# A change to a kernel

A Trainium2 kernel in Tile. Each change is traced through the code before it is run; then its result is given, and at the end why.

## The inputs

The reference program's inputs, by name, type and shape:

~~~text
x: float32 [8, 256, 256]
ctx_1024: float32 [8, 256, 256]
L0_attn_Wq: float32 [6, 256, 256]
L0_attn_bq: float32 [6, 256]
L0_attn_Wk: float32 [6, 256, 256]
L0_attn_bk: float32 [6, 256]
L0_attn_Wv: float32 [6, 256, 256]
L0_attn_bv: float32 [6, 256]
L0_attn_Wo: float32 [6, 256, 256]
L0_attn_bo: float32 [6, 256]
L0_attn_g1: float32 [6, 256]
L0_attn_be1: float32 [6, 256]
L0_attn_W1: float32 [6, 256, 1024]
L0_attn_b1: float32 [6, 1024]
L0_attn_W2: float32 [6, 1024, 256]
L0_attn_b2: float32 [6, 256]
L0_attn_g2: float32 [6, 256]
L0_attn_be2: float32 [6, 256]
L0_attn_gf: float32 [256]
L0_attn_bf: float32 [256]
L0_xattn_wq1: float32 [16, 16, 16]
L0_xattn_wk1: float32 [16, 16, 16]
L0_xattn_wq2: float32 [16, 16, 16]
L0_xattn_wk2: float32 [16, 16, 16]
L0_xattn_wv: float32 [16, 16, 16]
L0_xattn_wo: float32 [256, 256]
L0_xattn_gain: float32 []
L0_ffn_cn_w1: float32 [256, 256]
L0_ffn_cn_b1: float32 [256]
L0_ffn_cn_w2: float32 [256, 128]
L0_ffn_cn_b2: float32 [128]
L0_ffn_cn_w3: float32 [128, 64]
L0_ffn_cn_b3: float32 [64]
L0_ffn_cn_w4: float32 [64, 1]
L0_ffn_cn_b4: float32 [1]
L0_ffn_gc_w1: float32 [256, 128]
L0_ffn_gc_b1: float32 [128]
L0_ffn_gc_w2: float32 [128, 64]
L0_ffn_gc_b2: float32 [64]
L0_ffn_gc_w3: float32 [64, 1]
L0_ffn_gc_b3: float32 [1]
L0_ffn_adaptive_range: float32 [1]
~~~

## The kernel

This version passes the check below.

~~~python
import heapq
from contextlib import ExitStack
import concourse.bass as bass
import concourse.tile as tile
from concourse import mybir
from concourse.masks import make_identity
from concourse._compat import with_exitstack
F32 = mybir.dt.float32
F32R = mybir.dt.float32r
I32 = mybir.dt.int32
AF = mybir.ActivationFunctionType
ALU = mybir.AluOpType
AX = mybir.AxisListType
PSUM = bass.MemoryType.PSUM
DRAM = bass.MemoryType.DRAM
NB = 8
NLAY = 6
P = 128
GROUPS = ((0, 1, 2, 3), (4, 5, 6, 7))
T_Q = (0.0, 0.8)
T_S = (1.1, 0.9)
T_W = (2.3, 0.3)
T_F = (2.7, 1.0)
T_U = (0.8, 1.0)
T_FF = 1.0
def run_tasks(tasks):
    heap = [(t0, n, t0, ln, mk, None) for n, (t0, ln, mk) in enumerate(tasks)]
    heapq.heapify(heap)
    while heap:
        t, n, t0, ln, mk, g = heapq.heappop(heap)
        if g is None:
            g = mk()
            if g is None:
                continue
        try:
            f = next(g)
        except StopIteration:
            continue
        heapq.heappush(heap, (t0 + ln * f, n, t0, ln, mk, g))
@with_exitstack
def decoder_kernel(ctx: ExitStack, tc: tile.TileContext, A, out, nlay=NLAY, groups=GROUPS):
    nc = tc.nc
    pe, act, dve, pool, sp = nc.tensor, nc.scalar, nc.vector, nc.gpsimd, nc.sync
    cpool = ctx.enter_context(tc.tile_pool(name="const", bufs=1))
    sbp = ctx.enter_context(tc.tile_pool(name="sb", bufs=1))
    psp = ctx.enter_context(tc.tile_pool(name="ps", bufs=1, space=PSUM))
    drp = ctx.enter_context(tc.tile_pool(name="dr", bufs=1, space=DRAM))
    def C(name, shape, dt=F32):
        return cpool.tile(list(shape), dt, name=name)
    def S(tag, shape, dt=F32, bufs=1):
        return sbp.tile(list(shape), dt, tag=tag, name=tag, bufs=bufs)
    def T2(tag, bufs, dt=F32):
        return S(tag, [P, 2, 256], dt, bufs)
    PSB = {"q": 2, "f": 2, "a": 2, "av": 1, "u": 1}
    def PS(tag="q"):
        return psp.tile([P, 2, 256], F32, tag=tag, name="p_" + tag, bufs=PSB[tag])
    def mm3(o, w, x, start=True, stop=True):
        n = 3 * len(w)
        i = 0
        for (wh, wl), (xh, xl) in zip(w, x):
            for l, r in ((wh, xh), (wh, xl), (wl, xh)):
                pe.matmul(o, lhsT=l, rhs=r, start=start and i == 0, stop=stop and i == n - 1)
                i += 1
    def half(t):
        return slice(t * P, (t + 1) * P)
    xr = [C(f"xr{b}", [P, 2, 256]) for b in range(NB)]
    x_in = A["x"].rearrange("b (t p) d -> b p t d", p=P)
    out_v = out.rearrange("b (t p) d -> b p t d", p=P)
    sp.dma_start(out=xr[groups[0][0]], in_=x_in[groups[0][0]])
    ident = C("ident", [P, P])
    make_identity(nc, ident)
    maskT = C("maskT", [P, P])
    pool.memset(maskT, 1.0)
    pool.affine_select(maskT, maskT, [[-1, P]], ALU.is_ge, 0.0, base=0, channel_multiplier=1)
    maskT = maskT.unsqueeze(1).to_broadcast([P, 2, P])
    onesr = C("onesr", [P, P], F32R)
    pool.memset(onesr.bitcast(F32), 1.0)
    npass = nlay * len(groups)
    W = {}
    raws = {}
    def wload(kind, w, j=0):
        if w >= npass:
            return
        l = w % nlay
        r = T2("wraw", 2)
        if kind == "o":
            v = A["L0_attn_Wo"][l].rearrange("(g q c m) n -> q c m g n", q=2, c=2, m=16)
            for q in range(2):
                for c in range(2):
                    sp.dma_start(out=r[c * 64:(c + 1) * 64, q, :], in_=v[q, c])
        elif kind in "qkv":
            sp.dma_start(out=r, in_=A["L0_attn_W" + kind][l].rearrange("(k p) n -> p k n", p=P))
        elif kind == "1":
            sp.dma_start(out=r, in_=A["L0_attn_W1"][l].rearrange("(k p) (j n) -> j p k n", p=P, n=256)[j])
        else:
            sp.dma_start(out=r, in_=A["L0_attn_W2"][l].rearrange("(j k p) n -> j p k n", p=P, k=2)[j])
        raws[kind, w, j] = r
    def wprep(kind, w, j=0):
        if w >= npass:
            return
        r = raws.pop((kind, w, j))
        tag = {"1": "w1", "2": "w2"}.get(kind, "wa")
        h = T2(tag + "h", 4, F32R)
        lo = T2(tag + "l", 4, F32R)
        if kind in "qk":
            rv = r.rearrange("p k (m h d) -> p (k m) d h", m=2, h=8)
            hv = h.rearrange("p k (m d h) -> p (k m) d h", m=2, h=8)
            lv = lo.rearrange("p k (m d h) -> p (k m) d h", m=2, h=8)
        else:
            rv, hv, lv = r, h, lo
        dve.tensor_copy(hv, rv)
        pool.tensor_tensor(lv, rv, hv, ALU.subtract)
        W[kind, w, j] = (h, lo)
    bqk = C("bqk", [P, 2, NLAY, 2])
    nbqk = C("nbqk", [P, 2, NLAY, 2])
    bqk1 = C("bqk1", [P, 2, NLAY, 2])
    bcol = C("bcol", [P, 72])
    rowd = drp.tile([3, NLAY, 2, 256], F32, name="rowd")
    def prep_biases():
        qkraw = T2("hf", 3).rearrange("p a b -> p (a b)")[0:24, 0:P]
        sp.dma_start(out=qkraw[0:12], in_=A["L0_attn_bq"].rearrange("l (c p) -> (l c) p", p=P))
        sp.dma_start(out=qkraw[12:24], in_=A["L0_attn_bk"].rearrange("l (c p) -> (l c) p", p=P))
        qkp = T2("hf", 3).rearrange("p a b -> p (a b)")[0:24, 0:P]
        dve.tensor_copy(qkp.rearrange("r (d h) -> r d h", h=8), qkraw.rearrange("r (h d) -> r d h", h=8))
        pt = PS()
        pe.transpose(pt[:, 0, 0:24], qkp, ident[0:24, 0:24])
        dve.tensor_copy(bqk.rearrange("p a l c -> p (a l c)"), pt[:, 0, 0:24])
        dve.tensor_scalar(nbqk, bqk, -1.0, None, ALU.mult)
        dve.tensor_scalar(bqk1, bqk, 1.0, None, ALU.add)
        craw = T2("hf", 3).rearrange("p a b -> p (a b)")[0:72, 0:P]
        sp.dma_start(out=craw[0:48], in_=A["L0_attn_b1"].rearrange("l (c p) -> (l c) p", p=P))
        sp.dma_start(out=craw[48:60], in_=A["L0_attn_be1"].rearrange("l (c p) -> (l c) p", p=P))
        sp.dma_start(out=craw[60:72], in_=A["L0_attn_be2"].rearrange("l (c p) -> (l c) p", p=P))
        pt = PS()
        pe.transpose(pt[:, 0, 0:72], craw, ident[0:72, 0:72])
        dve.tensor_copy(bcol, pt[:, 0, 0:72])
        ra = T2("hf", 3)[0:18, 0, :]
        rb = T2("hf", 3)[0:18, 0, :]
        pool.memset(rb, 0.0)
        sp.dma_start(out=ra[0:6], in_=A["L0_attn_bv"])
        sp.dma_start(out=ra[6:12], in_=A["L0_attn_bo"])
        sp.dma_start(out=ra[12:18], in_=A["L0_attn_b2"])
        sp.dma_start(out=rb[7:12], in_=A["L0_attn_be2"][0:5])
        sp.dma_start(out=rb[12:18], in_=A["L0_attn_be1"])
        dve.tensor_tensor(ra, ra, rb, ALU.add)
        rh = T2("fh", 2, F32R)[0:18, 0, :]
        rl = T2("fl", 2, F32R)[0:18, 0, :]
        dve.tensor_copy(rh, ra)
        dve.tensor_tensor(rl, ra, rh, ALU.subtract)
        for i, t in enumerate((rh, rl)):
            sp.dma_start(out=rowd.rearrange("s l i n -> i (s l) n")[i], in_=t.bitcast(F32))
    rows, gb = {}, {}
    def rload(w):
        if w >= npass:
            return
        l = w % nlay
        t = S("rows", [66, 256], F32R, bufs=2)
        for s in range(3):
            sp.dma_start(out=t.bitcast(F32)[32 * s:32 * s + 2], in_=rowd[s, l])
        rows[w] = t
        for which in "12":
            t = S("gb" + which, [P, 256], bufs=2)
            sp.dma_start(out=t, in_=A["L0_attn_g" + which][l].unsqueeze(0).to_broadcast([P, 256]))
            gb[which, w] = t.unsqueeze(1).to_broadcast([P, 2, 256])
    def b1col(l, f):
        return bcol[:, l * 8 + f:l * 8 + f + 1]
    def be1col(l, c):
        return bcol[:, 48 + l * 2 + c:49 + l * 2 + c]
    def be2col(l, c):
        return bcol[:, 60 + l * 2 + c:61 + l * 2 + c]
    def rowbias(o, s, w):
        pe.matmul(o, lhsT=onesr[32 * s:32 * s + 2, :], rhs=rows[w][32 * s:32 * s + 2, :], start=False, stop=True)
    def rstd_of(var, n, eps=1e-5):
        v = S("nv", [P, 32], bufs=2)[:, 0:n]
        t = S("nt", [P, 32], bufs=2)[:, 0:n]
        z = S("nz", [P, 32], bufs=3)[:, 0:n]
        dve.tensor_scalar(v, var, eps, None, ALU.add)
        dve.tensor_scalar(t.bitcast(I32), v.bitcast(I32), 1, None, ALU.logical_shift_right)
        dve.tensor_scalar(z.bitcast(I32), t.bitcast(I32), -1, 0x5F3759DF, ALU.mult, ALU.add)
        for _ in range(3):
            dve.tensor_tensor(t, z, z, ALU.mult)
            dve.scalar_tensor_tensor(t, t, -0.5, v, ALU.mult, ALU.mult)
            dve.scalar_tensor_tensor(z, t, 1.5, z, ALU.add, ALU.mult)
        return z
    def normalize(y):
        st = S("bst", [P, 2, 6], bufs=2)
        mv = S("bmv", [P, 2, 2], bufs=2)
        for t in range(2):
            dve.bn_stats(st[:, t, :], y[:, t, :])
        for t in range(2):
            dve.bn_aggr(mv[:, t, :], st[:, t, :])
        z = rstd_of(mv[:, :, 1], 2)
        for t in range(2):
            dve.tensor_scalar(y[:, t, :], y[:, t, :], mv[:, t, 0:1], z[:, t:t + 1], ALU.subtract, ALU.mult)
    def transposed(y, tag="q"):
        pt = PS(tag)
        for t in range(2):
            for c in range(2):
                pe.transpose(pt[:, c, half(t)], y[:, t, half(c)], ident)
        return pt
    def to_T(y, bias, tag="q"):
        pt = transposed(y, tag)
        h = T2("xTh", 2, F32R)
        lo = T2("xTl", 2, F32R)
        if bias is None:
            act.activation(h, pt, AF.Identity)
            dve.tensor_tensor(lo, pt, h, ALU.subtract)
        else:
            for c in range(2):
                act.activation(h[:, c, :], pt[:, c, :], AF.Identity, bias=bias(c))
                dve.scalar_tensor_tensor(lo[:, c, :], pt[:, c, :], bias(c), h[:, c, :], ALU.add, ALU.subtract)
        return h, lo
    st = {}
    stq = [C(f"stq{i}", [P, 8, 256], F32R) for i in range(2)]
    stk = [C(f"stk{i}", [P, 8, 256], F32R) for i in range(2)]
    HB = [(stq[0], stk[0], 0), (stq[0], stk[0], 64), (stq[1], stk[1], 0)]
    HX = [(stq[1], stk[1], 64)]
    vaug = [C(f"vaug{i}", [P, 2, 16, 17]) for i in range(2)]
    for v in vaug:
        pool.memset(v[:, :, :, 16:17], 1.0)
    av_bank = PS("av")
    dve.memset(av_bank, 0.0)
    def stage_q(w, b, k, last):
        l = w % nlay
        tot = 4.4
        done = 0.0
        if l == 0 and k > 0:
            sp.dma_start(out=xr[b], in_=x_in[b])
        xh, xl = to_T(xr[b], None if l == 0 else (lambda c: be2col(l - 1, c)))
        done += 0.25
        yield done / tot
        xs = [(xh[:, c, :], xl[:, c, :]) for c in range(2)]
        hb = [HB[(2 * k + m) % 3] for m in range(2)]
        moves = []
        def move(a, m):
            sk, r0 = hb[m][a], hb[m][2]
            for j in range(3):
                sp.dma_start(out=sk.bitcast(F32)[r0 + 16 * j:r0 + 16 * j + 16], in_=moves[a][j].bitcast(F32)[:, m, :])
        for a, kind in enumerate("qk"):
            wh, wl = W[kind, w, 0]
            ps = PS()
            for m in range(2):
                mm3(ps[:, m, :], [(wh[:, c, half(m)], wl[:, c, half(m)]) for c in range(2)], xs)
                if m == 0:
                    done += 0.65
                    yield done / tot
            e = T2("hf", 3)
            for m in range(2):
                act.activation(e[:, m, :], ps[:, m, :], AF.Relu, scale=-1.0, bias=nbqk[:, a, l, m:m + 1])
            act.activation(e, e, AF.Exp, scale=-1.0)
            for m in range(2):
                dve.scalar_tensor_tensor(e[:, m, :], ps[:, m, :], bqk1[:, a, l, m:m + 1], e[:, m, :], ALU.add, ALU.max)
            h = T2("fh", 2, F32R)
            lo = T2("fl", 2, F32R)
            dve.tensor_copy(h, e)
            pool.tensor_tensor(lo, e, h, ALU.subtract)
            parts = (h, h, lo) if kind == "q" else (lo, h, h)
            moves.append(parts)
            move(a, 0)
            if last:
                wprep(kind, w + 1)
            done += 0.65
            yield done / tot
        wh, wl = W["v", w, 0]
        ps = PS()
        va = vaug[k % 2]
        for t in range(2):
            mm3(ps[:, t, :], [(xh[:, c, half(t)], xl[:, c, half(t)]) for c in range(2)],
                [(wh[:, c, :], wl[:, c, :]) for c in range(2)], stop=False)
            rowbias(ps[:, t, :], 0, w)
            done += 0.75
            if t == 0:
                yield done / tot
        act.copy(va[:, :, :, 0:16], ps.rearrange("p t (h m) -> p t h m", m=16))
        for a in range(2):
            move(a, 1)
        if last:
            wprep("v", w + 1)
        st[b] = dict(hb=hb, v=va)
        yield 1.0
    def stage_s(w, b, k):
        tot = 6.9
        done = 0.0
        d = st[b]
        hb, va = d["hb"], d["v"]
        avs = S("avs", [P, 4, 256])
        pend = []
        o = av_bank
        def av(hg):
            pr = pend[:2]
            del pend[:2]
            for jt in (1, 0):
                for c in range(4):
                    a1, a0 = pr[c // 2]
                    n = 256 if jt else 128
                    pe.matmul(o[32 * c:32 * c + 17, hg % 2, 0:n], lhsT=va[:, jt, 4 * hg + c, :],
                              rhs=(a1 if jt else a0)[:, c % 2, :], start=jt == 1, stop=jt == 0,
                              tile_position=(0, 32 * c))
            if hg % 2 == 1:
                act.copy(avs[:, hg - 1:hg + 1, :], o)
        for pr in range(8):
            p1 = PS("a")
            p0 = PS("a")
            for jt, pp in ((1, p1), (0, p0)):
                for e in range(2):
                    h = 2 * pr + e
                    (tq, tk, r0), s = hb[h // 8], h % 8
                    pe.matmul(pp[:, e, :], lhsT=tk[r0:r0 + 48, s, half(jt)], rhs=tq[r0:r0 + 48, s, :],
                              start=True, stop=True)
            a1 = T2("a1", 3)
            a0 = S("a0", [P, 2, P], bufs=3)
            act.copy(a1, p1)
            pool.affine_select(a1[:, :, P:256], a1[:, :, P:256], [[0, 2], [-1, P]], ALU.is_ge, 0.0, base=0, channel_multiplier=1)
            dve.tensor_tensor(a0, p0[:, :, 0:P], maskT, ALU.mult)
            pend.append((a1, a0))
            done += 0.44
            yield done / tot
            if pr >= 3 and pr % 2 == 1:
                av(pr // 2 - 1)
                done += 0.84
                yield done / tot
        av(3)
        num = T2("num", 1, F32R)
        numf = num.bitcast(F32)
        rb = T2("rb2", 1, F32R)
        rd = S("rd", [P, 32], bufs=2)
        for c in range(4):
            sp.dma_start(out=numf[(c % 2) * 64:(c % 2) * 64 + 64, c // 2, :], in_=avs[32 * c:32 * c + 16])
        sp.dma_start(out=rd, in_=avs[16:128:32])
        dve.tensor_scalar(rd, rd, 1e-6, None, ALU.add)
        dve.reciprocal(rd, rd)
        drt = drp.tile([4, 4, 256], F32, tag="drt", name="drt", bufs=3)
        sp.dma_start(out=drt, in_=rd)
        rbf = rb.bitcast(F32)
        for c in range(4):
            sp.dma_start(out=rbf[(c % 2) * 64:(c % 2) * 64 + 64, c // 2, :], in_=drt[c].unsqueeze(0).to_broadcast([16, 4, 256]))
        of = T2("hf", 3)
        dve.tensor_tensor(of, numf, rbf, ALU.mult)
        dve.tensor_copy(num, of)
        pool.tensor_tensor(rb, of, num, ALU.subtract)
        d["o"] = (num, rb)
        yield 1.0
    def stage_w(w, b, k, last):
        oh, ol = st[b]["o"]
        wh, wl = W["o", w, 0]
        ps = PS()
        for t in range(2):
            mm3(ps[:, t, :], [(oh[:, c, half(t)], ol[:, c, half(t)]) for c in range(2)],
                [(wh[:, c, :], wl[:, c, :]) for c in range(2)], stop=False)
            rowbias(ps[:, t, :], 1, w)
            yield 0.3 + 0.3 * t
        if last:
            wprep("o", w + 1)
        y = xr[b]
        dve.tensor_tensor(y, ps, y, ALU.add)
        normalize(y)
        pool.tensor_tensor(y, y, gb["1", w], ALU.mult)
        yield 1.0
    def stage_f(w, b, k, last):
        l = w % nlay
        tot = 11.0
        done = 0.0
        xh, xl = to_T(xr[b], lambda c: be1col(l, c), "f")
        xs = [(xh[:, c, :], xl[:, c, :]) for c in range(2)]
        done += 0.25
        yield done / tot
        hs = []
        for j in range(4):
            wh, wl = W["1", w, j]
            ps = PS("f")
            for m in range(2):
                mm3(ps[:, m, :], [(wh[:, c, half(m)], wl[:, c, half(m)]) for c in range(2)], xs)
                done += 0.65
                if m == 0:
                    yield done / tot
            hf = T2("hf", 3)
            for m in range(2):
                act.activation(hf[:, m, :], ps[:, m, :], AF.Gelu, bias=b1col(l, 2 * j + m))
            hh = T2("hh", 4, F32R)
            hl = T2("hl", 4, F32R)
            dve.tensor_copy(hh, hf)
            (pool if j % 2 == 0 else dve).tensor_tensor(hl, hf, hh, ALU.subtract)
            hs.append((hh, hl))
            yield done / tot
            if last:
                wprep("1", w + 1, j)
                if j < 2:
                    wload("1", w + 1, j + 2)
                else:
                    wload("2", w + 1, j - 2)
        ps = PS("f")
        for t in range(2):
            for j in range(4):
                wh, wl = W["2", w, j]
                hh, hl = hs[j]
                mm3(ps[:, t, :], [(hh[:, c, half(t)], hl[:, c, half(t)]) for c in range(2)],
                    [(wh[:, c, :], wl[:, c, :]) for c in range(2)], start=j == 0, stop=False)
                done += 0.65
                if last and t == 1:
                    wprep("2", w + 1, j)
                    if j < 2:
                        wload("2", w + 1, j + 2)
                if j < 3:
                    yield done / tot
            rowbias(ps[:, t, :], 2, w)
            yield done / tot
        y = xr[b]
        dve.tensor_tensor(y, ps, y, ALU.add)
        normalize(y)
        pool.tensor_tensor(y, y, gb["2", w], ALU.mult)
        yield 1.0
    XA = {}
    gain = C("gain", [P, 1])
    def prep_xattn():
        sp.dma_start(out=gain, in_=A["L0_xattn_gain"].unsqueeze(0).to_broadcast([P, 1]))
        bdm = S("ocx", [P, 2, 256], bufs=1).rearrange("p a b -> p (a b)")[:, 0:P]
        pool.memset(bdm, 1.0)
        bd3 = bdm.rearrange("p (h d) -> p h d", d=16)
        pool.affine_select(bd3, bd3, [[-16, 8], [0, 16]], ALU.is_ge, 0.0, base=0, channel_multiplier=1)
        pool.affine_select(bd3, bd3, [[16, 8], [0, 16]], ALU.is_ge, 0.0, base=15, channel_multiplier=-1)
        def blocks(mat, c, perm=False):
            raw = S("wxr", [P, 16], bufs=2)
            sp.dma_start(out=raw, in_=A["L0_xattn_" + mat].rearrange("(c h) e d -> c (h e) d", c=2)[c])
            bd = S("wxb", [P, P], bufs=2)
            dve.tensor_tensor(bd.rearrange("p (h d) -> p h d", h=8), raw.unsqueeze(1).to_broadcast([P, 8, 16]), bd3, ALU.mult)
            if not perm:
                return bd
            bp = S("wxb", [P, P], bufs=2)
            dve.tensor_copy(bp.rearrange("p (x d h) -> p x d h", x=2, h=4), bd.rearrange("p (x h d) -> p x d h", x=2, h=4))
            return bp
        mh, ml = C("xmh", [P, 2, 256], F32R), C("xml", [P, 2, 256], F32R)
        pt = PS()
        for mp in range(2):
            for c in range(2):
                pe.matmul(pt[:, mp, half(c)], lhsT=blocks(f"wq{mp + 1}", c), rhs=blocks(f"wk{mp + 1}", c), start=True, stop=True)
        for mp in range(2):
            def pv(a):
                return a[:, mp, :].rearrange("p (ch h d) -> p ch d h", ch=4, h=4)
            def qv(a):
                return a[:, mp, :].rearrange("p (ch d h) -> p ch d h", ch=4, h=4)
            act.copy(qv(mh), pv(pt))
            dve.tensor_tensor(qv(ml), pv(pt), qv(mh), ALU.subtract)
        wv = C("xwv", [P, 2, P])
        pt = PS()
        for c in range(2):
            pe.transpose(pt[:, 0, half(c)], blocks("wv", c, True), ident)
        dve.tensor_copy(wv, pt[:, 0, :].rearrange("p (c n) -> p c n", c=2))
        wo = drp.tile([P, 2, 256], F32, name="xwo")
        raw = T2("hf", 3)
        sp.dma_start(out=raw, in_=A["L0_xattn_wo"].rearrange("(t p) f -> p t f", p=P))
        pt = transposed(raw)
        wt = T2("hf", 3)
        dve.tensor_copy(wt, pt)
        sp.dma_start(out=wo, in_=wt)
        XA.update(mh=mh, ml=ml, wv=wv, wo=wo)
    rowb = {}
    def prep_rows():
        for nm, src in (("be2", A["L0_attn_be2"][nlay - 1]), ("gf", A["L0_attn_gf"]), ("bf", A["L0_attn_bf"])):
            t = C("row_" + nm, [P, 256])
            sp.dma_start(out=t, in_=src.unsqueeze(0).to_broadcast([P, 256]))
            rowb[nm] = t.unsqueeze(1).to_broadcast([P, 2, 256])
    def stage_p(b):
        y = xr[b]
        x0 = T2("hf", 3)
        sp.dma_start(out=x0, in_=x_in[b])
        pool.tensor_tensor(x0, x0, rowb["bf"], ALU.add)
        pool.tensor_tensor(y, y, rowb["be2"], ALU.add)
        normalize(y)
        pool.tensor_tensor(y, y, rowb["gf"], ALU.mult)
        pool.tensor_tensor(y, y, x0, ALU.add)
        yield 0.6
        normalize(y)
        yield 1.0
    xst = {}
    def stage_u(b, c, hh, hx, lean):
        tq, tk, r0 = hx
        ups = ["u"] if lean else ["u", "f", "a", "f", "a", "q"]
        nps = [0]
        def UP():
            nps[0] += 1
            return PS(ups[nps[0] % len(ups)])
        if hh == 0:
            cx = S("cx", [P, 2, P], bufs=1)
            sp.dma_start(out=cx, in_=A["ctx_1024"].rearrange("b (t p) d -> b p t d", p=P)[b, :, :, half(c)])
            cq = S("cq", [P, 2, P], bufs=1)
            dve.tensor_copy(cq.rearrange("p t (x d h) -> p (t x) d h", x=2, h=4), cx.rearrange("p t (x h d) -> p (t x) d h", x=2, h=4))
            pt = UP()
            for t in range(2):
                pe.transpose(pt[:, 0, half(t)], xr[b][:, t, half(c)], ident)
                pe.transpose(pt[:, 1, half(t)], cq[:, t, :], ident)
            xh = T2("xch", 1, F32R)
            xl = T2("xcl", 1, F32R)
            cf = S("cq", [P, 2, P], bufs=1).rearrange("p t n -> p (t n)")
            act.copy(xh, pt)
            dve.tensor_tensor(xl, pt, xh, ALU.subtract)
            act.copy(cf, pt[:, 1, :])
            yield 0.03
            ps = UP()
            for mp in range(2):
                cs = half(c)
                mm3(ps[:, mp, :], [(XA["mh"][:, mp, cs], XA["ml"][:, mp, cs])], [(xh[:, 0, :], xl[:, 0, :])])
            qh = T2("xqh", 1, F32R)
            ql = T2("xql", 1, F32R)
            act.copy(qh, ps)
            dve.tensor_tensor(ql, ps, qh, ALU.subtract)
            yield 0.06
            ps = UP()
            for t in range(2):
                pe.matmul(ps[:, 0, half(t)], lhsT=cf[:, half(t)], rhs=XA["wv"][:, c, :], start=True, stop=True)
            vx = S("vx", [P, 2, P], bufs=1)
            act.copy(vx, ps[:, 0, :].rearrange("p (t n) -> p t n", t=2))
            if c == 0:
                xst[b] = {"oc": T2("ocx", 1)}
            xst[b].update(k=(xh, xl), q=(qh, ql), v=vx)
            yield 0.08
        d = xst[b]
        (kh, kl), (qh, ql), vx, oc = d["k"], d["q"], d["v"], d["oc"]
        rs = slice(64 * hh, 64 * hh + 64)
        for j in range(3):
            o = slice(r0 + 16 * j, r0 + 16 * j + 16)
            for mp in range(2):
                sp.dma_start(out=tq.bitcast(F32)[o, 4 * mp:4 * mp + 4, :], in_=(qh, qh, ql)[j].bitcast(F32)[rs, mp, :])
            sp.dma_start(out=tk.bitcast(F32)[o, 0:4, :], in_=(kl, kh, kh)[j].bitcast(F32)[rs, 1, :])
        yield 0.2
        def scores(h, s):
            p = T2("pp", 3) if lean else T2("hh", 4)
            nm = S("nm", [P, 2], bufs=3)
            sm = S("sm", [P, 2], bufs=3)
            ps = UP()
            for mp in range(2):
                pe.matmul(ps[:, mp, :], lhsT=tq[r0:r0 + 48, 4 * mp + h, half(s)], rhs=tk[r0:r0 + 48, h, :],
                          start=True, stop=True)
            dve.tensor_reduce(nm, ps, AX.X, ALU.max)
            dve.tensor_scalar(nm, nm, -0.25, None, ALU.mult)
            for mp in range(2):
                act.activation(p[:, mp, :], ps[:, mp, :], AF.Exp, bias=nm[:, mp:mp + 1], scale=0.25,
                               accum_out=sm[:, mp:mp + 1])
            return p, sm
        def combine(p, sm):
            dve.reciprocal(sm, sm)
            dve.tensor_scalar(sm[:, 1:2], sm[:, 1:2], gain, None, ALU.mult)
            pool.tensor_scalar(p[:, 1, :], p[:, 1, :], sm[:, 1:2], 0.0, ALU.mult, ALU.add)
            dve.scalar_tensor_tensor(p[:, 0, :], p[:, 0, :], sm[:, 0:1], p[:, 1, :], ALU.mult, ALU.subtract)
        def turn(h, pr):
            pt = UP()
            for s in range(2):
                for t in range(2):
                    pe.transpose(pt[:, t, half(s)], pr[s][:, 0, half(t)], ident)
            aT = T2("aT", 1) if lean else T2("hl", 4)
            act.copy(aT, pt)
            return h, pt, aT
        def values(h, pt, aT):
            hl = 4 * hh + h
            for s in range(2):
                for t in range(2):
                    pe.matmul(pt[:, s, 0:16], lhsT=aT[:, t, half(s)], rhs=vx[:, t, hl * 16:hl * 16 + 16],
                              start=t == 0, stop=t == 1)
            c0 = (8 * c + hl) * 16
            dve.tensor_copy(oc[:, :, c0:c0 + 16], pt[:, :, 0:16])
        for h in range(4):
            pr = []
            for s in range(2):
                p, sm = scores(h, s)
                pr.append(p)
                yield 0.2 + 0.2 * h + 0.05 * (s + 1)
                combine(p, sm)
            tn = turn(h, pr)
            yield 0.2 + 0.2 * h + 0.15
            values(*tn)
            yield 0.2 + 0.2 * (h + 1)
    def stage_xo(b):
        oc = xst[b]["oc"]
        sm = S("osm", [P, 32], bufs=2)
        vr = S("ovr", [P, 32], bufs=2)
        sq = T2("hf", 3)
        o3 = oc.rearrange("p t (h m) -> p (t h) m", m=16)
        s3 = sq.rearrange("p t (h m) -> p (t h) m", m=16)
        dve.tensor_reduce(sm, o3, AX.X, ALU.add)
        dve.tensor_scalar(sm, sm, 1.0 / 16, None, ALU.mult)
        dve.tensor_tensor(o3, o3, sm.unsqueeze(2).to_broadcast([P, 32, 16]), ALU.subtract)
        act.activation(sq, oc, AF.Square)
        dve.tensor_reduce(vr, s3, AX.X, ALU.add)
        dve.tensor_scalar(vr, vr, 1.0 / 16, None, ALU.mult)
        z = rstd_of(vr, 32)
        dve.tensor_tensor(o3, o3, z.unsqueeze(2).to_broadcast([P, 32, 16]), ALU.mult)
        wo = T2("hf", 3)
        sp.dma_start(out=wo, in_=XA["wo"])
        yield 0.4
        pt = transposed(oc)
        oT = T2("hf", 3)
        act.copy(oT, pt)
        ps = PS()
        for t in range(2):
            for c in range(2):
                pe.matmul(ps[:, t, :], lhsT=oT[:, c, half(t)], rhs=wo[:, c, :], start=c == 0, stop=c == 1)
        y = xr[b]
        dve.tensor_tensor(y, ps, y, ALU.add)
        normalize(y)
        yield 1.0
    FW = {}
    def prep_ffn():
        def keep(nm, shape, src, parts=P):
            t = C("f_" + nm, [P] + shape)
            sp.dma_start(out=t[0:parts], in_=src)
            FW[nm] = t[0:parts]
        def col(x):
            return x.unsqueeze(1)
        keep("c1", [2, 256], A["L0_ffn_cn_w1"].rearrange("(k p) n -> p k n", p=P))
        keep("c2", [2, P], A["L0_ffn_cn_w2"].rearrange("(k p) n -> p k n", p=P))
        keep("c3", [64], A["L0_ffn_cn_w3"])
        keep("w4", [1], A["L0_ffn_cn_w4"], 64)
        keep("g2", [64], A["L0_ffn_gc_w2"])
        keep("g3", [1], A["L0_ffn_gc_w3"], 64)
        keep("cb1", [2], A["L0_ffn_cn_b1"].rearrange("(c p) -> p c", p=P))
        keep("cb2", [1], col(A["L0_ffn_cn_b2"]))
        keep("cb3", [1], col(A["L0_ffn_cn_b3"]), 64)
        keep("gb1", [1], col(A["L0_ffn_gc_b1"]))
        keep("gb2", [1], col(A["L0_ffn_gc_b2"]), 64)
        for nm, src in (("cb4", "cn_b4"), ("gb3", "gc_b3"), ("ar", "adaptive_range")):
            keep(nm, [1], A["L0_ffn_" + src].unsqueeze(0).to_broadcast([P, 1]))
        for nm in ("cb4", "gb3"):
            dve.tensor_scalar(FW[nm], FW[nm], 0.5, None, ALU.mult)
        ars = C("f_ars", [P, 3])
        dve.tensor_scalar(ars[:, 0:1], FW["ar"], 0.3, None, ALU.mult)
        dve.tensor_scalar(ars[:, 1:2], FW["ar"], 0.7, None, ALU.mult)
        FW["ars"] = ars
    fst = {}
    def stage_ff(b, cyc):
        if cyc == 0:
            fst[b] = {"o": xr[b]}
        d = fst[b]
        o = d["o"]
        pt = transposed(o)
        xf = T2("hf", 3)
        act.copy(xf, pt)
        if cyc == 0:
            sm = S("gsum", [P, 2], bufs=2)
            dve.tensor_reduce(sm, pt, AX.X, ALU.add)
            dve.tensor_scalar(sm, sm, 1.0 / 256, None, ALU.mult)
            w1 = T2("hf", 3)[:, :, 0:P]
            sp.dma_start(out=w1, in_=A["L0_ffn_gc_w1"].rearrange("(k p) n -> p k n", p=P))
        yield 0.1
        ps = PS()
        for m in range(2):
            for c in range(2):
                pe.matmul(ps[:, m, :], lhsT=FW["c1"][:, c, half(m)], rhs=xf[:, c, :], start=c == 0, stop=c == 1)
        hf = T2("hf", 3)
        for m in range(2):
            act.activation(hf[:, m, :], ps[:, m, :], AF.Gelu, bias=FW["cb1"][:, m:m + 1])
        if cyc == 0:
            pg = PS()
            for c in range(2):
                pe.matmul(pg[:, 0, 0:1], lhsT=w1[:, c, :], rhs=sm[:, c:c + 1], start=c == 0, stop=c == 1)
            g1 = S("gg1", [P, 1], bufs=2)
            act.activation(g1, pg[:, 0, 0:1], AF.Gelu, bias=FW["gb1"])
        yield 0.5
        ps = PS()
        for c in range(2):
            pe.matmul(ps[:, 0, :], lhsT=FW["c2"][:, c, :], rhs=hf[:, c, :], start=c == 0, stop=c == 1)
        h2 = T2("hf", 3)[:, 0, :]
        act.activation(h2, ps[:, 0, :], AF.Gelu, bias=FW["cb2"])
        if cyc == 0:
            pg = PS()
            pe.matmul(pg[0:64, 0, 0:1], lhsT=FW["g2"], rhs=g1, start=True, stop=True)
            g2 = S("gg2", [64, 1], bufs=2)
            act.activation(g2, pg[0:64, 0, 0:1], AF.Gelu, bias=FW["gb2"])
        yield 0.7
        ps = PS()
        pe.matmul(ps[0:64, 0, :], lhsT=FW["c3"], rhs=h2, start=True, stop=True)
        h3 = T2("hf", 3)[0:64, 0, :]
        act.activation(h3, ps[0:64, 0, :], AF.Gelu, bias=FW["cb3"])
        if cyc == 0:
            pg = PS()
            pe.matmul(pg[:, 0, 0:1], lhsT=g2.to_broadcast([64, P]), rhs=FW["g3"], start=True, stop=True)
            gt = S("gt", [P, 1], bufs=2)
            act.activation(gt, pg[:, 0, 0:1], AF.Tanh, bias=FW["gb3"], scale=0.5)
            base = S("base", [P, 1], bufs=4)
            dve.scalar_tensor_tensor(base, gt, 1.0, FW["ars"][:, 1:2], ALU.add, ALU.mult)
            dve.tensor_tensor(base, base, FW["ar"], ALU.subtract)
            dve.tensor_scalar(base, base, 0.1, None, ALU.add)
            d["base"] = base
        yield 0.8
        pz = PS()
        for t in range(2):
            pe.matmul(pz[:, 0, t:t + 1], lhsT=h3[:, half(t)], rhs=FW["w4"], start=True, stop=True)
        cp = S("cp", [P, 4], bufs=2)
        act.activation(cp[:, 0:2], pz[:, 0, 0:2], AF.Tanh, bias=FW["cb4"], scale=0.5)
        dve.tensor_scalar(cp[:, 0:2], cp[:, 0:2], 1.0, FW["ars"][:, 0:1], ALU.add, ALU.mult)
        dve.tensor_scalar(cp[:, 0:2], cp[:, 0:2], d["base"], None, ALU.add)
        dve.tensor_scalar(cp[:, 2:4], cp[:, 0:2], -1.0, None, ALU.mult)
        yield 0.9
        no = T2("fo", 2)
        for t in range(2):
            for q, src, neg in ((0, 2, 0), (1, 3, 2), (2, 0, 2), (3, 1, 0)):
                qs, ss = slice(64 * q, 64 * q + 64), slice(64 * src, 64 * src + 64)
                dve.scalar_tensor_tensor(no[:, t, qs], o[:, t, ss], cp[:, neg + t:neg + t + 1], o[:, t, qs], ALU.mult, ALU.add)
        if cyc == 2:
            y = xr[b]
            dve.tensor_tensor(y, y, no, ALU.add)
            normalize(y)
            sp.dma_start(out=out_v[b], in_=y)
        d["o"] = no
        yield 1.0
    tasks = []
    def hook(t, f):
        tasks.append((t, 0.0, f))
    base = 0.0
    k = 0
    ready = {}
    for gi, grp in enumerate(groups):
        n = len(grp)
        per = max(n, 4)
        for l in range(nlay):
            w = gi * nlay + l
            for i, b in enumerate(grp):
                s = base + i
                last = i == n - 1
                tasks.append((s, T_Q[1], lambda w=w, b=b, k=k, last=last: stage_q(w, b, k, last)))
                tasks.append((s + T_S[0], T_S[1], lambda w=w, b=b, k=k: stage_s(w, b, k)))
                tasks.append((s + T_W[0], T_W[1], lambda w=w, b=b, k=k, last=last: stage_w(w, b, k, last)))
                tasks.append((s + T_F[0], T_F[1], lambda w=w, b=b, k=k, last=last: stage_f(w, b, k, last)))
                ready[b] = s + T_F[0] + T_F[1] + 0.3
                k += 1
            def loads(w=w):
                for kk in "qkv":
                    wload(kk, w + 1)
                rload(w + 1)
            def loado(w=w):
                wload("o", w + 1)
                wload("1", w + 1, 0)
                wload("1", w + 1, 1)
            hook(base + n - 1, loads)
            hook(base + n - 1 + T_W[0] - 0.5, loado)
            base += per
    end1 = base - per + n - 1 + T_F[0] + T_F[1]
    s = 0.0
    nu = 0
    for grp in groups:
        for b in grp:
            r = ready[b]
            tasks.append((r, 0.3, lambda b=b: stage_p(b)))
            s = max(s, r + 0.5)
            for c in range(2):
                for hh in range(2):
                    lean = s < end1
                    hxs = HX if lean else HX + HB
                    hx = hxs[nu % len(hxs)]
                    nu += 1
                    tasks.append((s, 1.0 if lean else T_U[1], lambda b=b, c=c, hh=hh, hx=hx, lean=lean: stage_u(b, c, hh, hx, lean)))
                    s += 1.0 if lean else T_U[0]
            tasks.append((s + 0.4, 0.5, lambda b=b: stage_xo(b)))
            for cyc in range(3):
                tasks.append((s + 1 + cyc * T_FF, T_FF, lambda b=b, cyc=cyc: stage_ff(b, cyc)))
    first_post = min(ready.values())
    hook(max(first_post - 4, 3), prep_rows)
    hook(max(first_post - 3, 4), prep_xattn)
    hook(max(first_post - 2, 5), prep_ffn)
    for kk in "qkv":
        wload(kk, 0)
    wprep("q", 0)
    prep_biases()
    for kk in "kv":
        wprep(kk, 0)
    rload(0)
    wload("o", 0)
    wload("1", 0, 0)
    wload("1", 0, 1)
    def first1():
        wprep("o", 0)
        for j in range(4):
            wprep("1", 0, j)
            if j < 2:
                wload("1", 0, j + 2)
            else:
                wload("2", 0, j - 2)
    def first2():
        for j in range(4):
            wprep("2", 0, j)
            if j < 2:
                wload("2", 0, j + 2)
    hook(0.9, first1)
    hook(1.6, first2)
    run_tasks(tasks)
_INS = [
    "x", "ctx_1024",
    "L0_attn_Wq", "L0_attn_bq", "L0_attn_Wk", "L0_attn_bk", "L0_attn_Wv", "L0_attn_bv", "L0_attn_Wo", "L0_attn_bo",
    "L0_attn_g1", "L0_attn_be1", "L0_attn_W1", "L0_attn_b1", "L0_attn_W2", "L0_attn_b2", "L0_attn_g2", "L0_attn_be2",
    "L0_attn_gf", "L0_attn_bf",
    "L0_xattn_wq1", "L0_xattn_wk1", "L0_xattn_wq2", "L0_xattn_wk2", "L0_xattn_wv", "L0_xattn_wo", "L0_xattn_gain",
    "L0_ffn_cn_w1", "L0_ffn_cn_b1", "L0_ffn_cn_w2", "L0_ffn_cn_b2", "L0_ffn_cn_w3", "L0_ffn_cn_b3", "L0_ffn_cn_w4", "L0_ffn_cn_b4",
    "L0_ffn_gc_w1", "L0_ffn_gc_b1", "L0_ffn_gc_w2", "L0_ffn_gc_b2", "L0_ffn_gc_w3", "L0_ffn_gc_b3", "L0_ffn_adaptive_range",
]
def kernel(**inputs):
    import numpy as _np
    import concourse.bacc as _bacc
    from concourse.bass_utils import run_bass_kernel_spmd as _run
    nc = _bacc.Bacc("TRN2", target_bir_lowering=False, num_devices=1)
    arrays, args = {}, {}
    for name in _INS:
        a = _np.ascontiguousarray(inputs[name])
        if a.ndim == 0:
            a = a.reshape(1)
        arrays[f"in_{name}_dram"] = a
        args[name] = nc.dram_tensor(f"in_{name}_dram", a.shape, mybir.dt.from_np(a.dtype), kind="ExternalInput").ap()
    out = nc.dram_tensor("out_0_dram", (8, 256, 256), F32, kind="ExternalOutput").ap()
    with tile.TileContext(nc, schedule_with_timeline_sim=True) as tc:
        decoder_kernel(tc, args, out)
    r = _run(nc, [arrays], core_ids=[0])
    return r.results[0]["out_0_dram"]
~~~

## The check

Each version is built for the chip and then run in the instruction-level simulator with its race detector on. The run must end, and the outputs must be finite and agree with the reference within bounds. A version can fail by a data race, a semaphore race, a deadlock, NaN or inf, wrong values, a read of memory that it has not written, or a refusal by the build. The simulator fills memory that was never written with NaN and refuses most reads of bytes that still belong to an earlier tile. Tile gives a tile its slot at its first write; tiles of one tag take their slots in the order in which the code first writes them, while other ready work may be reordered; a deadlock over slots is found when the kernel is built.

## Change 1, to the kernel above

~~~diff
--- before.py
+++ after.py
@@ -16,7 +16,7 @@
 NB = 8
 NLAY = 6
 P = 128
-GROUPS = ((0, 1, 2, 3), (4, 5, 6, 7))
+GROUPS = ((0, 1, 2, 3, 4, 5, 6, 7),)
 T_Q = (0.0, 0.8)
 T_S = (1.1, 0.9)
 T_W = (2.3, 0.3)
@@ -158,8 +158,10 @@
         for s in range(3):
             sp.dma_start(out=t.bitcast(F32)[32 * s:32 * s + 2], in_=rowd[s, l])
         rows[w] = t
-        for which in "12":
-            t = S("gb" + which, [P, 256], bufs=2)
+    def gload(which, w):
+        if w < npass:
+            l = w % nlay
+            t = S("gb" + which, [P, 256], bufs=1)
             sp.dma_start(out=t, in_=A["L0_attn_g" + which][l].unsqueeze(0).to_broadcast([P, 256]))
             gb[which, w] = t.unsqueeze(1).to_broadcast([P, 2, 256])
     def b1col(l, f):
@@ -215,6 +217,10 @@
     stk = [C(f"stk{i}", [P, 8, 256], F32R) for i in range(2)]
     HB = [(stq[0], stk[0], 0), (stq[0], stk[0], 64), (stq[1], stk[1], 0)]
     HX = [(stq[1], stk[1], 64)]
+    H4 = HB + HX
+    KX = (nlay - 1) * len(groups[0])
+    for t in stk:
+        pool.memset(t.bitcast(F32), 1.0)
     vaug = [C(f"vaug{i}", [P, 2, 16, 17]) for i in range(2)]
     for v in vaug:
         pool.memset(v[:, :, :, 16:17], 1.0)
@@ -230,7 +236,7 @@
         done += 0.25
         yield done / tot
         xs = [(xh[:, c, :], xl[:, c, :]) for c in range(2)]
-        hb = [HB[(2 * k + m) % 3] for m in range(2)]
+        hb = [H4[(2 * k + m) % 4] if k < KX else HB[(2 * k + m) % 3] for m in range(2)]
         moves = []
         def move(a, m):
             sk, r0 = hb[m][a], hb[m][2]
@@ -308,7 +314,7 @@
                     pe.matmul(pp[:, e, :], lhsT=tk[r0:r0 + 48, s, half(jt)], rhs=tq[r0:r0 + 48, s, :],
                               start=True, stop=True)
             a1 = T2("a1", 3)
-            a0 = S("a0", [P, 2, P], bufs=3)
+            a0 = S("a0", [P, 2, P], bufs=2)
             act.copy(a1, p1)
             pool.affine_select(a1[:, :, P:256], a1[:, :, P:256], [[0, 2], [-1, P]], ALU.is_ge, 0.0, base=0, channel_multiplier=1)
             dve.tensor_tensor(a0, p0[:, :, 0:P], maskT, ALU.mult)
@@ -355,6 +361,8 @@
         dve.tensor_tensor(y, ps, y, ALU.add)
         normalize(y)
         pool.tensor_tensor(y, y, gb["1", w], ALU.mult)
+        if last:
+            gload("1", w + 1)
         yield 1.0
     def stage_f(w, b, k, last):
         l = w % nlay
@@ -408,6 +416,8 @@
         dve.tensor_tensor(y, ps, y, ALU.add)
         normalize(y)
         pool.tensor_tensor(y, y, gb["2", w], ALU.mult)
+        if last:
+            gload("2", w + 1)
         yield 1.0
     XA = {}
     gain = C("gain", [P, 1])
@@ -433,13 +443,12 @@
         for mp in range(2):
             for c in range(2):
                 pe.matmul(pt[:, mp, half(c)], lhsT=blocks(f"wq{mp + 1}", c), rhs=blocks(f"wk{mp + 1}", c), start=True, stop=True)
+        mf = T2("hf", 3)
         for mp in range(2):
-            def pv(a):
-                return a[:, mp, :].rearrange("p (ch h d) -> p ch d h", ch=4, h=4)
-            def qv(a):
-                return a[:, mp, :].rearrange("p (ch d h) -> p ch d h", ch=4, h=4)
-            act.copy(qv(mh), pv(pt))
-            dve.tensor_tensor(qv(ml), pv(pt), qv(mh), ALU.subtract)
+            act.mul(mf[:, mp, :].rearrange("p (ch d h) -> p ch d h", ch=4, h=4),
+                    pt[:, mp, :].rearrange("p (ch h d) -> p ch d h", ch=4, h=4), 0.25)
+        dve.tensor_copy(mh, mf)
+        dve.tensor_tensor(ml, mf, mh, ALU.subtract)
         wv = C("xwv", [P, 2, P])
         pt = PS()
         for c in range(2):
@@ -452,6 +461,7 @@
         wt = T2("hf", 3)
         dve.tensor_copy(wt, pt)
         sp.dma_start(out=wo, in_=wt)
+        prep_vx()
         XA.update(mh=mh, ml=ml, wv=wv, wo=wo)
     rowb = {}
     def prep_rows():
@@ -472,102 +482,116 @@
         normalize(y)
         yield 1.0
     xst = {}
+    vx = [C(f"vx{i}", [P, 2, 8, 32]) for i in range(2)]
+    def prep_vx():
+        for v in vx:
+            pool.memset(v, 0.0)
+            pool.memset(v[:, :, :, 16:17], 1.0)
+    nun = [0]
     def stage_u(b, c, hh, hx, lean):
         tq, tk, r0 = hx
-        ups = ["u"] if lean else ["u", "f", "a", "f", "a", "q"]
-        nps = [0]
+        ring = "u" if lean else "qfau"
         def UP():
-            nps[0] += 1
-            return PS(ups[nps[0] % len(ups)])
+            nun[0] += 1
+            return PS(ring[nun[0] % len(ring)])
         if hh == 0:
             cx = S("cx", [P, 2, P], bufs=1)
             sp.dma_start(out=cx, in_=A["ctx_1024"].rearrange("b (t p) d -> b p t d", p=P)[b, :, :, half(c)])
             cq = S("cq", [P, 2, P], bufs=1)
-            dve.tensor_copy(cq.rearrange("p t (x d h) -> p (t x) d h", x=2, h=4), cx.rearrange("p t (x h d) -> p (t x) d h", x=2, h=4))
+            pool.tensor_copy(cq.rearrange("p t (x d h) -> p (t x) d h", x=2, h=4), cx.rearrange("p t (x h d) -> p (t x) d h", x=2, h=4))
             pt = UP()
             for t in range(2):
                 pe.transpose(pt[:, 0, half(t)], xr[b][:, t, half(c)], ident)
                 pe.transpose(pt[:, 1, half(t)], cq[:, t, :], ident)
-            xh = T2("xch", 1, F32R)
-            xl = T2("xcl", 1, F32R)
-            cf = S("cq", [P, 2, P], bufs=1).rearrange("p t n -> p (t n)")
+            if lean:
+                xh, xl = T2("xch", 1, F32R), T2("xcl", 1, F32R)
+                qh, ql = T2("xqh", 1, F32R), T2("xql", 1, F32R)
+            else:
+                xh, xl = T2("wah", 4, F32R), T2("wal", 4, F32R)
+                qh, ql = T2("wah", 4, F32R), T2("wal", 4, F32R)
+            cf = S("cf", [P, 256], bufs=1)
             act.copy(xh, pt)
             dve.tensor_tensor(xl, pt, xh, ALU.subtract)
-            act.copy(cf, pt[:, 1, :])
-            yield 0.03
+            dve.tensor_copy(cf, pt[:, 1, :])
+            yield 0.06
             ps = UP()
             for mp in range(2):
-                cs = half(c)
-                mm3(ps[:, mp, :], [(XA["mh"][:, mp, cs], XA["ml"][:, mp, cs])], [(xh[:, 0, :], xl[:, 0, :])])
-            qh = T2("xqh", 1, F32R)
-            ql = T2("xql", 1, F32R)
+                mm3(ps[:, mp, :], [(XA["mh"][:, mp, half(c)], XA["ml"][:, mp, half(c)])], [(xh[:, 0, :], xl[:, 0, :])])
             act.copy(qh, ps)
             dve.tensor_tensor(ql, ps, qh, ALU.subtract)
-            yield 0.06
+            yield 0.12
             ps = UP()
             for t in range(2):
                 pe.matmul(ps[:, 0, half(t)], lhsT=cf[:, half(t)], rhs=XA["wv"][:, c, :], start=True, stop=True)
-            vx = S("vx", [P, 2, P], bufs=1)
-            act.copy(vx, ps[:, 0, :].rearrange("p (t n) -> p t n", t=2))
+            va = vx[(2 * b + c) % 2]
+            act.copy(va[:, :, :, 0:16], ps[:, 0, :].rearrange("p (t h m) -> p t h m", t=2, m=16))
             if c == 0:
-                xst[b] = {"oc": T2("ocx", 1)}
-            xst[b].update(k=(xh, xl), q=(qh, ql), v=vx)
-            yield 0.08
+                xst[b] = {"oc": T2("ocx", 1 if lean else 1)}
+            xst[b].update(k=(xh, xl), q=(qh, ql), v=va)
+            yield 0.18
         d = xst[b]
-        (kh, kl), (qh, ql), vx, oc = d["k"], d["q"], d["v"], d["oc"]
+        (kh, kl), (qh, ql), va, oc = d["k"], d["q"], d["v"], d["oc"]
         rs = slice(64 * hh, 64 * hh + 64)
         for j in range(3):
             o = slice(r0 + 16 * j, r0 + 16 * j + 16)
-            for mp in range(2):
-                sp.dma_start(out=tq.bitcast(F32)[o, 4 * mp:4 * mp + 4, :], in_=(qh, qh, ql)[j].bitcast(F32)[rs, mp, :])
+            sp.dma_start(out=tq.bitcast(F32)[o], in_=(qh, qh, ql)[j].bitcast(F32)[rs])
             sp.dma_start(out=tk.bitcast(F32)[o, 0:4, :], in_=(kl, kh, kh)[j].bitcast(F32)[rs, 1, :])
-        yield 0.2
-        def scores(h, s):
-            p = T2("pp", 3) if lean else T2("hh", 4)
-            nm = S("nm", [P, 2], bufs=3)
-            sm = S("sm", [P, 2], bufs=3)
-            ps = UP()
-            for mp in range(2):
-                pe.matmul(ps[:, mp, :], lhsT=tq[r0:r0 + 48, 4 * mp + h, half(s)], rhs=tk[r0:r0 + 48, h, :],
-                          start=True, stop=True)
-            dve.tensor_reduce(nm, ps, AX.X, ALU.max)
-            dve.tensor_scalar(nm, nm, -0.25, None, ALU.mult)
-            for mp in range(2):
-                act.activation(p[:, mp, :], ps[:, mp, :], AF.Exp, bias=nm[:, mp:mp + 1], scale=0.25,
-                               accum_out=sm[:, mp:mp + 1])
-            return p, sm
-        def combine(p, sm):
-            dve.reciprocal(sm, sm)
-            dve.tensor_scalar(sm[:, 1:2], sm[:, 1:2], gain, None, ALU.mult)
-            pool.tensor_scalar(p[:, 1, :], p[:, 1, :], sm[:, 1:2], 0.0, ALU.mult, ALU.add)
-            dve.scalar_tensor_tensor(p[:, 0, :], p[:, 0, :], sm[:, 0:1], p[:, 1, :], ALU.mult, ALU.subtract)
-        def turn(h, pr):
-            pt = UP()
+        yield 0.3
+        nm = S("nm", [P, 2, 8], bufs=2)
+        for h in range(4):
             for s in range(2):
+                ps = UP()
+                for mp in range(2):
+                    pe.matmul(ps[:, mp, :], lhsT=tq[r0:r0 + 48, 2 * h + mp, half(s)], rhs=tk[r0:r0 + 48, h, :],
+                              start=True, stop=True)
+                dve.tensor_reduce(nm[:, s, 2 * h:2 * h + 2], ps, AX.X, ALU.max)
+                yield 0.3 + 0.025 * (2 * h + s + 1)
+        nx = S("nx", [P, 2, 2, 8], F32R, bufs=2)
+        dve.tensor_scalar(nx[:, :, 0, :], nm, -1.0, None, ALU.mult)
+        dve.scalar_tensor_tensor(nx[:, :, 1, :], nm, -1.0, nx[:, :, 0, :], ALU.mult, ALU.subtract)
+        pt = UP()
+        for s in range(2):
+            pe.transpose(pt[0:16, 0, half(s)], nx.bitcast(F32)[:, s].rearrange("p j n -> p (j n)"), ident)
+        mx = S("mx", [16, 256], bufs=1 if lean else 1)
+        dve.tensor_copy(mx, pt[0:16, 0, :])
+        sp.dma_start(out=tq.bitcast(F32)[r0 + 48:r0 + 50], in_=mx)
+        yield 0.55
+        o = None
+        for mp in range(2):
+            es = []
+            for h in range(4):
+                ps = UP()
                 for t in range(2):
-                    pe.transpose(pt[:, t, half(s)], pr[s][:, 0, half(t)], ident)
-            aT = T2("aT", 1) if lean else T2("hl", 4)
-            act.copy(aT, pt)
-            return h, pt, aT
-        def values(h, pt, aT):
-            hl = 4 * hh + h
+                    pe.matmul(ps[:, t, :], lhsT=tk[r0:r0 + 50, h, half(t)], rhs=tq[r0:r0 + 50, 2 * h + mp, :],
+                              start=True, stop=True)
+                e = T2("pp", 4) if lean else T2("w1h", 4, F32R).bitcast(F32) if h % 2 == 0 else T2("w1l", 4, F32R).bitcast(F32)
+                act.activation(e, ps, AF.Exp)
+                es.append(e)
+                yield 0.55 + 0.2 * mp + 0.05 * h
+            if o is None:
+                o = UP()
+            for t in range(2):
+                for h in range(4):
+                    pe.matmul(o[32 * h:32 * h + 32, mp, :], lhsT=va[:, t, 4 * hh + h, :], rhs=es[h][:, t, :],
+                              start=t == 0, stop=t == 1, tile_position=(0, 32 * h))
+            yield 0.75 + 0.2 * mp
+        ov = T2("aT", 1) if lean else T2("hh", 4)
+        act.copy(ov, o)
+        pt = UP()
+        for mp in range(2):
             for s in range(2):
-                for t in range(2):
-                    pe.matmul(pt[:, s, 0:16], lhsT=aT[:, t, half(s)], rhs=vx[:, t, hl * 16:hl * 16 + 16],
-                              start=t == 0, stop=t == 1)
-            c0 = (8 * c + hl) * 16
-            dve.tensor_copy(oc[:, :, c0:c0 + 16], pt[:, :, 0:16])
-        for h in range(4):
-            pr = []
-            for s in range(2):
-                p, sm = scores(h, s)
-                pr.append(p)
-                yield 0.2 + 0.2 * h + 0.05 * (s + 1)
-                combine(p, sm)
-            tn = turn(h, pr)
-            yield 0.2 + 0.2 * h + 0.15
-            values(*tn)
-            yield 0.2 + 0.2 * (h + 1)
+                pe.transpose(pt[:, mp, half(s)], ov[:, mp, half(s)], ident)
+        p5 = pt.rearrange("p m (s h n) -> p m s h n", s=2, h=4)
+        rc = S("rc", [P, 2, 2, 4], bufs=2)
+        dve.reciprocal(rc, p5[:, :, :, :, 16])
+        dve.tensor_scalar(rc[:, 1], rc[:, 1], gain, None, ALU.mult)
+        c0 = (8 * c + 4 * hh) * 16
+        og = oc[:, :, c0:c0 + 64].rearrange("p s (h n) -> p s h n", h=4)
+        o2 = S("o2", [P, 2, 4, 16], bufs=2)
+        for mp, dst in ((0, og), (1, o2)):
+            dve.tensor_tensor(dst, p5[:, mp, :, :, 0:16], rc[:, mp].unsqueeze(3).to_broadcast([P, 2, 4, 16]), ALU.mult)
+        pool.tensor_tensor(og, og, o2, ALU.subtract)
+        yield 1.0
     def stage_xo(b):
         oc = xst[b]["oc"]
         sm = S("osm", [P, 32], bufs=2)
@@ -762,6 +786,8 @@
     for kk in "kv":
         wprep(kk, 0)
     rload(0)
+    gload("1", 0)
+    gload("2", 0)
     wload("o", 0)
     wload("1", 0, 0)
     wload("1", 0, 1)
~~~

### Trace

1. Hunks in order.
   - `GROUPS`: one group of eight, so `npass` = 6 and `per` = 8.
   - `rload`/`gload`: the `gb1`, `gb2` tiles move to `gload` with bufs 1.
   - `H4`, `KX`, and memsets of both `stk` tiles to 1.0.
   - `stage_q`: ring of four half slots while `k < KX`.
   - `a0`: bufs 3 to 2.
   - `gload` calls in `stage_w`, `stage_f`.
   - `prep_xattn`: matrices scaled by 0.25 through `mf`; `prep_vx()` added.
   - `stage_u`: rewritten with `vx` constants, tags `cf`, `nx`, `mx`, `rc`, `o2`, `pp` at 4, and PSUM ring `"u"` or `"qfau"`.
   - Initial `gload` calls.

2. Groups and times. `base` starts at 0 and grows by 8 per layer, so layer 5 has s = 40..47. `ready[0]` = 40 + 2.7 + 1.0 + 0.3 = 44. After the loop `base` = 48 and `end1` = 48 - 8 + 7 + 3.7 = 50.7. The first unit has s = max(0, 44.5) = 44.5, which is below 50.7, so `lean` is true. Units at 44.5, 45.5, 46.5, 47.5, 48.5, 49.5 and 50.5 are lean; 51.5 is the first that is not. The lean path is certainly traced.

3. `gb` with one buffer. Is an old gain overwritten before its last reader? `gload("1", w + 1)` follows the `last` item's `pool.tensor_tensor(y, y, gb["1", w], ALU.mult)`. Earlier items were emitted at smaller times, and the next layer's first `stage_w` comes at base + 8 + 2.3, after the load at about base + 7 + 2.6. The single slot is released by emitted readers, so this closes.

4. Half slots. For k = 0 the ring gives 0, 1; k = 1 gives 2, 3; k = 39 gives 78 % 4 = 2 and 3, so `HX` is used. KX = 5 * 8 = 40, and from k = 40 only `HB` is used. The first unit on `HX` is emitted at 44.5, after the scores of k = 39 at about 41. Tile orders the overwrite against those reads. Closed.

5. The additive rows. Scores with max use `tk[r0:r0 + 50, h, ...]`. Who writes rows 48 and 49 of `tk`? Only `pool.memset(t.bitcast(F32), 1.0)`; the moves and unit loads end at r0 + 47. In `tq` those rows come from `mx`, partition j*8 + n, with n = 2h + mp. The `[16, 256]` source lands in `[2, 8, 256]` in the same element order. For r0 = 64 the operand ends at partition 113. Consistent.

6. Query layout. `qh[rs]` has 64 rows (d h), each with (mp, 256); written to 16 rows of 8 * 256 this gives index 2h + mp, as read by `tq[..., 2 * h + mp, ...]`. The scale 0.25 now sits in `mf`, and the exponent drops `scale=0.25`. Values agree on this point.

7. `vx`. `va = vx[(2 * b + c) % 2]` is `vx[c]`; column 16 is 1.0, columns 17 to 31 zero, so each output quadrant's 32 partitions are all written. The transposed sum sits at index 16 and `rc` takes its reciprocal. The transposes read written partitions only. No uninitialised read.

8. PSUM slots in a lean unit. `PSB` is unchanged: `"u": 1`. With `ring = "u"`, `ring[nun[0] % 1]` is always `"u"`. First trip, mp = 0: four `ps` tiles take the bank in turn, each released after its `Exp`. Then `if o is None: o = UP()` and the matmuls to `o[..., 0, :]` take the only slot. Trip mp = 1: `ps = UP()` needs the same slot for its first matmul. Is `o` released before that? Its later accesses are the matmuls to `o[..., 1, :]`, which need `es` of mp = 1, and `act.copy(ov, o)`. Those `es` come from the `ps` that waits. No line frees `o`: a cycle on every schedule, found when the kernel is built.

9. Non-lean ring. There `o` takes one of four tags in a cycle and the other three keep moving; `"u"` can meet the same block when the ring returns to it. It is secondary to step 8.

10. Space. Does the new set of tiles fit? Growth in bytes per partition: `vx` constants +4096, old `vx` -1024, `gb` -2048, `a0` -1024, `pp` +2048, `cf` +1024, `mx` +1024, `o2` +1024, and `nm`, `nx`, `rc` less `sm` about +464. The net is about +5584, so the total must be formed.

11. Constants: `xr` 16384; `ident`, `maskT`, `onesr` 1536; biases 576; `stq`/`stk` 32768; `vaug` 4352; `xmh`/`xml` 4096; `xwv` 1024; the three rows 3072; `f_` tiles and `gain` about 3644; `vx` 4096. Sum about 71548.

12. Pool `sb`: `wraw` 4096; `wa`, `w1`, `w2` pairs 49152; `hf` 6144; `fh`/`fl` 8192; `rows` 2048; `gb` 2048; `xTh`/`xTl` 8192; `avs` 4096; `a1` 6144; `a0` 2048; `num`, `rb2` 4096; `hh`/`hl` 16384; `ocx` 2048; `wxr`/`wxb` 1152; `cx`, `cq`, `cf` 3072; `xch`, `xcl`, `xqh`, `xql` 8192; `pp` 8192; `aT` 2048; `mx` 1024; `o2` 1024; `fo` 4096; small tiles about 2400. Sum about 145888.

13. Total about 217436 bytes. The Trainium skill, in "SBUF — State Buffer", leaves about 208 KiB of each partition after the descriptor scratch, which is 212992 bytes. The new version is over by about 4400 bytes. The version before, 5584 smaller, comes to about 211850 and fits by about 1 KB, which agrees with its passing. Rounding of small tiles only adds.

14. Which is met first? Both end the build. The pools' sizes follow from tags, bufs and tile sizes, while the slot cycle appears only when instructions are given slots in order. The printed lines do not show the builder's order. The pools close at the end of `decoder_kernel`, before the context schedules on exit, so a lack of space would probably be reported first.

15. Weighing. A pass is nearly excluded: the lean unit's single `"u"` bank forms a certain cycle, and the byte total exceeds the usable partition. The forecast is a build refusal for lack of SBUF space; if the usable size were a few KiB larger than stated, the slot deadlock of step 8 would be met instead.

Verdict before the run: the build refuses it (chance of passing: 2 in 100).

### Result

The version was refused by the build.

~~~text
ValueError: Not enough space for pool "sb" with 142.875 kb per partition, max_allocated=0 in MemoryType.SB. There was 137.65625 kb per partition left
  Pool allocated at kernel.py:45
  line 833, in kernel: decoder_kernel(tc, args, out)
~~~

## Trying a fix

Steps 10 to 13 found the refusal: pool "sb" asks for 142.875 kb where 137.65625 kb is left, 5344 bytes too much. Step 8 found the slot cycle on `"u"` behind it. Beyond both, step 4's Closed misses k = 40, whose first half takes `HB[2]` at about 40.16, before item 39's scores of heads 4 to 7 at about 40.22.

~~~diff
--- before.py
+++ after.py
@@ -237,5 +237,5 @@
         yield done / tot
         xs = [(xh[:, c, :], xl[:, c, :]) for c in range(2)]
-        hb = [H4[(2 * k + m) % 4] if k < KX else HB[(2 * k + m) % 3] for m in range(2)]
+        hb = [H4[(2 * k + m) % 4] if k < KX else HB[(2 * (k - KX) + m) % 3] for m in range(2)]
         moves = []
         def move(a, m):
@@ -432,9 +432,9 @@
             raw = S("wxr", [P, 16], bufs=2)
             sp.dma_start(out=raw, in_=A["L0_xattn_" + mat].rearrange("(c h) e d -> c (h e) d", c=2)[c])
-            bd = S("wxb", [P, P], bufs=2)
+            bd = S("pp", [P, P], bufs=4)
             dve.tensor_tensor(bd.rearrange("p (h d) -> p h d", h=8), raw.unsqueeze(1).to_broadcast([P, 8, 16]), bd3, ALU.mult)
             if not perm:
                 return bd
-            bp = S("wxb", [P, P], bufs=2)
+            bp = S("pp", [P, P], bufs=4)
             dve.tensor_copy(bp.rearrange("p (x d h) -> p x d h", x=2, h=4), bd.rearrange("p (x h d) -> p x d h", x=2, h=4))
             return bp
@@ -510,5 +510,5 @@
                 xh, xl = T2("wah", 4, F32R), T2("wal", 4, F32R)
                 qh, ql = T2("wah", 4, F32R), T2("wal", 4, F32R)
-            cf = S("cf", [P, 256], bufs=1)
+            cf = S("cx", [P, 256], bufs=1)
             act.copy(xh, pt)
             dve.tensor_tensor(xl, pt, xh, ALU.subtract)
@@ -553,9 +553,10 @@
         for s in range(2):
             pe.transpose(pt[0:16, 0, half(s)], nx.bitcast(F32)[:, s].rearrange("p j n -> p (j n)"), ident)
-        mx = S("mx", [16, 256], bufs=1 if lean else 1)
+        mx = S("cx", [P, 256], bufs=1)[0:16]
         dve.tensor_copy(mx, pt[0:16, 0, :])
         sp.dma_start(out=tq.bitcast(F32)[r0 + 48:r0 + 50], in_=mx)
         yield 0.55
-        o = None
+        c0 = (8 * c + 4 * hh) * 16
+        og = oc[:, :, c0:c0 + 64].rearrange("p s (h n) -> p s h n", h=4)
         for mp in range(2):
             es = []
@@ -569,27 +570,24 @@
                 es.append(e)
                 yield 0.55 + 0.2 * mp + 0.05 * h
-            if o is None:
-                o = UP()
+            o = UP()
             for t in range(2):
                 for h in range(4):
-                    pe.matmul(o[32 * h:32 * h + 32, mp, :], lhsT=va[:, t, 4 * hh + h, :], rhs=es[h][:, t, :],
+                    pe.matmul(o[32 * h:32 * h + 32, 0, :], lhsT=va[:, t, 4 * hh + h, :], rhs=es[h][:, t, :],
                               start=t == 0, stop=t == 1, tile_position=(0, 32 * h))
+            ov = T2("hf", 3) if lean else T2("hh", 4)
+            act.copy(ov[:, 0, :], o[:, 0, :])
+            pt = UP()
+            for s in range(2):
+                pe.transpose(pt[:, 0, half(s)], ov[:, 0, half(s)], ident)
+            p4 = pt[:, 0, :].rearrange("p (s h n) -> p s h n", s=2, h=4)
+            rc = S("rc", [P, 2, 4], bufs=2)
+            dve.reciprocal(rc, p4[:, :, :, 16])
+            if mp == 1:
+                dve.tensor_scalar(rc, rc, gain, None, ALU.mult)
+            dst = S("cq", [P, 2, 4, 16], bufs=1) if mp == 1 else og
+            dve.tensor_tensor(dst, p4[:, :, :, 0:16], rc.unsqueeze(3).to_broadcast([P, 2, 4, 16]), ALU.mult)
+            if mp == 1:
+                pool.tensor_tensor(og, og, dst, ALU.subtract)
             yield 0.75 + 0.2 * mp
-        ov = T2("aT", 1) if lean else T2("hh", 4)
-        act.copy(ov, o)
-        pt = UP()
-        for mp in range(2):
-            for s in range(2):
-                pe.transpose(pt[:, mp, half(s)], ov[:, mp, half(s)], ident)
-        p5 = pt.rearrange("p m (s h n) -> p m s h n", s=2, h=4)
-        rc = S("rc", [P, 2, 2, 4], bufs=2)
-        dve.reciprocal(rc, p5[:, :, :, :, 16])
-        dve.tensor_scalar(rc[:, 1], rc[:, 1], gain, None, ALU.mult)
-        c0 = (8 * c + 4 * hh) * 16
-        og = oc[:, :, c0:c0 + 64].rearrange("p s (h n) -> p s h n", h=4)
-        o2 = S("o2", [P, 2, 4, 16], bufs=2)
-        for mp, dst in ((0, og), (1, o2)):
-            dve.tensor_tensor(dst, p5[:, mp, :, :, 0:16], rc[:, mp].unsqueeze(3).to_broadcast([P, 2, 4, 16]), ALU.mult)
-        pool.tensor_tensor(og, og, o2, ALU.subtract)
         yield 1.0
     def stage_xo(b):
~~~

Dropping `aT` frees 2048 bytes, and `cf`, `mx`, `o2` and `wxb` 1024 each: 6144 against 5344 missing. Every `"u"` tile is now released before the next one is written, and k = 40 and 41 start on halves no longer read. The lean `ov` adds an `hf` tile, but none held across a yield, so at most three are live. `ocx` is first written at 0.7, after the earlier `stage_xo` at 0.6. A further hidden fault in the rewritten unit is the main risk. Chance of passing: 77 in 100.

The patched version passed the check.

The pass confirms that the space now suffices and that the build meets no slot cycle; the patched version was not run on a chip. It cures the fault and keeps the change. It gives up some room for overlap: `cf` and `mx` share `cx`, and the output is now copied, transposed and scaled in two turns. This run did not test the `hb` line or the move of `o` alone, so it proves neither.

## Why change 1 failed

The pools of one memory share its space: the message sets the whole size of "sb" against what is left there, and constants that the code names after `sbp` is opened count against it too. The change draws on the space twice: +4096 bytes of constants with the new `vx`, and a net +1344 inside "sb". Those 5440 bytes met only 96 spare ones, and that margin alone had kept the kernel before within the space.

On a chip. The build refuses this version, so no program exists and nothing reaches a chip.

The trace in hindsight. The forecast was right: steps 10 to 13 decided it by adding up the pools, and the result settles step 14's doubt, since space is refused first.

With each tile rounded up to 32 bytes, step 10's "about +5584" is 5440, step 11's "Sum about 71548" is 71872, and step 12's "small tiles about 2400" is 2816, so its "Sum about 145888" is 146304. By the message, 71872 + 140960 = 212832 bytes were to be had for both pools, 160 fewer than step 13's 212992. So its "over by about 4400 bytes" is 5344, and its "fits by about 1 KB" is 96 bytes.

Step 8's cycle over the single `"u"` bank was never reached by a run. The patched version does not have it: `o = UP()` now stands inside the `mp` loop, and `act.copy(ov[:, 0, :], o[:, 0, :])` comes before the next tile of that tag is written.

Step 4's "Closed" holds for `HX`, not for `HB` at k = 40. There `(2 * k + m) % 3` gives 2 for m = 0, the half that k = 39 still uses. Tile keeps the order of the code for accesses to the same bytes, and the code writes the new queries before the scores of heads 4 to 7 read the old ones, so those scores would be wrong. No run showed it alone. The patched version counts from `k - KX` and starts at half 0.

To carry over. When a change adds tags, buffers or constants to a kernel whose SBUF is nearly full, add up every pool in bytes with each tile rounded up to 32, since here only 96 bytes were spare.
